# A change to a kernel

A Trainium2 kernel in raw Bass for eight cores. Each change is traced through the code before it is run; then its result is given, and at the end why.

## The inputs

From the reference program:

~~~python
kernel_name = 'mk_adaln_d1_jaxref_1024_bcaef6'
def setup_inputs(seed: int = 0):
    np.random.seed(seed)
    _w = jnp.asarray
    def _L0_attn_setup():
        import jax, jax.numpy as jnp
        import numpy as np
        B, S, H = (8, 1024, 1024)
        HEADS = 8
        HD = H // HEADS
        LAMBDA_INIT = 0.8
        LN_EPS = 1e-05
        key = jax.random.key(seed)
        ks = jax.random.split(key, 16)
        xavier = float(np.sqrt(6.0 / (H + H)))
        inp = {'hidden_states': jax.random.normal(ks[0], (B, S, H), dtype=jnp.float32), 'Wq': jax.random.uniform(ks[1], (H, H), jnp.float32, -xavier, xavier), 'bq': jnp.zeros((H,), jnp.float32), 'Wk': jax.random.uniform(ks[2], (H, H), jnp.float32, -xavier, xavier), 'bk': jnp.zeros((H,), jnp.float32), 'Wv': jax.random.uniform(ks[3], (H, H), jnp.float32, -xavier, xavier), 'bv': jnp.zeros((H,), jnp.float32), 'Wo': jax.random.uniform(ks[4], (H, H), jnp.float32, -xavier, xavier), 'bo': jnp.zeros((H,), jnp.float32), 'lambda_q1': 0.02 * jax.random.normal(ks[5], (HD,), jnp.float32), 'lambda_k1': 0.02 * jax.random.normal(ks[6], (HD,), jnp.float32), 'lambda_q2': 0.02 * jax.random.normal(ks[7], (HD,), jnp.float32), 'lambda_k2': 0.02 * jax.random.normal(ks[8], (HD,), jnp.float32), 'ln_w': jnp.ones((H,), jnp.float32), 'ln_b': jnp.zeros((H,), jnp.float32)}
        return inp
    _L0_attn_in = _L0_attn_setup()
    def _L0_ffn_setup():
        import jax, jax.numpy as jnp
        import numpy as np
        N_EMBD = 1024
        N_STATE = 4096
        key = jax.random.key(seed)
        k_x, k_w1, k_b1, k_w2, k_b2 = jax.random.split(key, 5)
        x = jax.random.normal(k_x, (4, 2048, N_EMBD), dtype=jnp.float32)
        w1 = jax.random.normal(k_w1, (N_EMBD, N_STATE), dtype=jnp.float32) * (1.0 / np.sqrt(N_EMBD))
        b1 = jax.random.normal(k_b1, (N_STATE,), dtype=jnp.float32) * 0.02
        w2 = jax.random.normal(k_w2, (N_STATE, N_EMBD), dtype=jnp.float32) * (1.0 / np.sqrt(N_STATE))
        b2 = jax.random.normal(k_b2, (N_EMBD,), dtype=jnp.float32) * 0.02
        return {'x': x, 'w1': w1, 'b1': b1, 'w2': w2, 'b2': b2}
    _L0_ffn_in = _L0_ffn_setup()
    _L0_c = _w((lambda *s: np.random.randn(*s).astype(np.float32) * 0.05)(8, 1024))
    _L0_wmod = _w((lambda *s: np.random.randn(*s).astype(np.float32) * 0.05)(1024, 6 * 1024) * (1024 ** -0.5))
    _d = {
        "L0_attn_hidden_states": _L0_attn_in["hidden_states"],
        "L0_attn_Wq": _L0_attn_in["Wq"],
        "L0_attn_bq": _L0_attn_in["bq"],
        "L0_attn_Wk": _L0_attn_in["Wk"],
        "L0_attn_bk": _L0_attn_in["bk"],
        "L0_attn_Wv": _L0_attn_in["Wv"],
        "L0_attn_bv": _L0_attn_in["bv"],
        "L0_attn_Wo": _L0_attn_in["Wo"],
        "L0_attn_bo": _L0_attn_in["bo"],
        "L0_attn_lambda_q1": _L0_attn_in["lambda_q1"],
        "L0_attn_lambda_k1": _L0_attn_in["lambda_k1"],
        "L0_attn_lambda_q2": _L0_attn_in["lambda_q2"],
        "L0_attn_lambda_k2": _L0_attn_in["lambda_k2"],
        "L0_attn_ln_w": _L0_attn_in["ln_w"],
        "L0_attn_ln_b": _L0_attn_in["ln_b"],
        "L0_ffn_w1": _L0_ffn_in["w1"],
        "L0_ffn_b1": _L0_ffn_in["b1"],
        "L0_ffn_w2": _L0_ffn_in["w2"],
        "L0_ffn_b2": _L0_ffn_in["b2"],
        "L0_c": _L0_c,
        "L0_wmod": _L0_wmod,
    }
    _x0 = _d["L0_attn_hidden_states"]
    _d["L0_attn_hidden_states"] = jax.random.normal(jax.random.fold_in(jax.random.key(seed), 1), (8, 4096, 1024), dtype=_x0.dtype)
    del _x0
    return _d
~~~

## The kernel

This version passes the check below. Parts that the changes do not touch are left out, as marked.

~~~python
import itertools
import numpy as np
from contextlib import ExitStack
import concourse.bass as bass
import concourse.mybir as mybir
from concourse.bass_utils import run_bass_kernel_spmd
F32 = mybir.dt.float32
BF16 = mybir.dt.bfloat16
AF = mybir.ActivationFunctionType
ALU = mybir.AluOpType
AXX = mybir.AxisListType.X
B, S, H, HEADS, HD, FF = 8, 4096, 1024, 8, 128, 4096
NT = S // 128
KT = H // 128
MT = FF // 128
CW = 512
NC = S // CW
QCW = 1024
NQC = S // QCW
NSEG = HEADS * NQC
NG = NSEG * NT
EPS = 1e-5
ISQ = float(1.0 / np.sqrt(HD))
LAMBDA_INIT = 0.8
OUT_SCALE = 1.0 - LAMBDA_INIT
NEG_HALF_LN_HD = float(-0.5 * np.log(HD))
R0 = 16512
RV = R0 + 65536
RW = RV + 33024
SL = [RW + 32768, RW + 49152, RW + 65536]
EX = SL[2] + 16384
AO = EX + 6144
SQ = AO + 4096
STG = SQ + 2048
CN = STG + 16384
C_C, C_BQ, C_BK, C_LNW, C_LNB, C_B1, C_L = 0, 8, 16, 24, 32, 40, 72
ORDER = [(h, qc) for h in range(6) for qc in range(NQC)]
ORDER += [(h, qc) for qc in range(NQC) for h in (6, 7)]
AVJ = [(0, 0), (0, 129), (0, 258), (1, 0), (1, 129), (1, 258), (2, 0), (2, 129)]
LAG = 3
class Waits:
    def __init__(self, engine):
        self.engine = engine
        self.passed = {}
    def wait_ge(self, sem, value):
        if self.passed.get(sem.name, 0) < value:
            self.engine.wait_ge(sem, value)
            self.passed[sem.name] = value
def use(atoms, after, before=()):
    return list(before), list(atoms), list(after)
def proj_use(h, c, w, after):
    return use([[("proj", h, c, w, kt)] for kt in range(KT)], [("proj_out", h, c, w)] + after)
def proj_uses(h, between):
    for c in range(NC):
        yield proj_use(h, c, 0, [] if c else [("square", h, c, 0)])
        if c:
            yield use([[("norm", h, c - 1)]], [("norm_out", h, c - 1), ("square", h, c, 0)])
        yield proj_use(h, c, 1, [("square", h, c, 1)])
        yield from between.get(c, ())
    yield use([[("norm", h, NC - 1)]], [("norm_out", h, NC - 1), ("bound_a", h)])
def bound_uses(h):
    yield use([[("bound_t", h)]], [("bound_t_out", h)])
    yield use([[("bound_b", h)]], [])
def mod2_use(j):
    load = [("mod2_load", j + 1)] if j < 7 else []
    atoms = [[("mod2", j, i, kt) for i in (i2, i2 + 1) for kt in range(KT)] for i2 in (0, 2)]
    return use(atoms, load + [("mod2_out", j)])
def head_uses(h):
    between = {1: [mod2_use(2 * h)], 5: [mod2_use(2 * h + 1)]} if h < 4 else {}
    if h >= 1:
        between[0] = bound_uses(h + 1)
    yield from proj_uses(h + 2, between)
def fold_uses():
    for ch in range(2):
        for i in range(2):
            yield use([[("wo_fold", ch, i, kt)] for kt in range(KT)],
                      [("wo_fold_out", ch, i, n) for n in range(KT if i else 1)])
def tile_uses(t):
    def more(n, *steps):
        return list(steps) if t + n < NT else []
    def back(n, *steps):
        return list(steps) if t >= n else []
    n = 3 if t >= NT - 10 else 2
    yield use([[("wo", t, 0, kt)] for kt in range(KT)],
              [("wo_out", t, 0)] + more(1, ("xg", t + 1))
              + back(1, ("norm2", t - 1), ("h2_store", t - 1)) + more(2, ("x_load", t + 2)))
    yield use([[("wo", t, 1, kt)] for kt in range(KT)],
              [("wo_out", t, 1)] + more(n, ("aoT_load", t + n), ("aoR_load", t + n))
              + [("x1_store", t)]
              + more(1, ("ao_stats", t + 1)) + [("x1_stats", t)])
FOLD_IT = 24 * NT + 14
TILE_IT = 26 * NT + 13
AT = {0: [("mod2_load", 0)], 24 * NT: [("wo_load",)],
      26 * NT + 2: [("aoR_load", 0), ("aoT_load", 0), ("aoR_load", 1), ("aoT_load", 1),
                   ("x_load", 0), ("x_load", 1), ("xg", 0)],
      TILE_IT - 2: [("ao_stats", 0)],
      30 * NT + 8: [("h2_load", 0)], 30 * NT + 20: [("h2_mod", 0)]}
for _n in range(16):
    AT[4 * NT + 16 + 34 * _n] = AT.get(4 * NT + 16 + 34 * _n, []) + [("cast", _n)]
for _n in range(8):
    AT[24 * NT + 40 + 8 * _n] = AT.get(24 * NT + 40 + 8 * _n, []) + [("w1_load", _n)]
class Filler:
    def __init__(self, steps):
        self.steps, self.todo = steps, []
        self.atoms = self.after = None
        self.pause, self.credit, self.end = 0, 0.0, 0
    def give(self, uses, end):
        self.todo += uses
        self.end = end
    def left(self):
        return sum(len(a) for _, a, _ in self.todo) + len(self.atoms or ())
    def begin(self):
        before, self.atoms, self.after = self.todo.pop(0)
        self.atoms = list(self.atoms)
        self.steps.extend(before)
    def atom(self):
        self.steps.extend(self.atoms.pop(0))
        if not self.atoms:
            self.steps.extend(self.after)
            self.atoms = None
            self.pause = 2
    def half(self, half, keep=False, least=0):
# ... lines 123 to 125 left out
        if self.atoms is None:
            if not self.todo or keep and len(self.todo[0][1]) == 1:
                return
        room = max(1.0, self.end - half - 2.0 * len(self.todo))
        self.credit = min(2.0, self.credit + self.left() / room)
        n = max(least, int(self.credit))
        for _ in range(n):
            if self.atoms is None:
                if self.pause or not self.todo:
                    break
                self.begin()
            if keep and len(self.atoms) == 1:
                break
            self.credit -= 1.0
            self.atom()
    def rest(self):
        while self.todo or self.atoms:
            if self.atoms is None:
                self.begin()
            self.atom()
        self.pause = 0
def stages():
    steps = []
    fill = Filler(steps)
    tiles = list(range(NT))
    for g in range(NG + 2):
        pos = g % NT
        steps.extend(AT.get(g, ()))
        if g < 24 * NT and g % (NQC * NT) == 0:
            fill.give(head_uses(g // (NQC * NT)), 2 * (g + NQC * NT) - 8)
        elif g == 24 * NT:
            fill.give(bound_uses(7), 2 * FOLD_IT)
        elif g == FOLD_IT:
            fill.give(fold_uses(), 2 * TILE_IT - 30)
        elif g >= TILE_IT and (g - TILE_IT) % 8 == 0 and g < NG - 8:
            fill.give(tile_uses(tiles.pop(0)), 2 * g + 16)
        border = pos < 4 and g >= 4
        if g < NG:
            steps.append(("qk", g))
            fill.half(2 * g, border and pos >= 1, 2 if border and pos == 2 else 0)
        if g == NG:
            steps.append(("avp", g - 2))
        elif g < NG and pos in (1, 3) and g > 1:
            steps.append(("avp", g - 3))
        elif g < NG and pos >= 4:
            steps.append(("av", g - 2))
        if g < NG:
            fill.half(2 * g + 1, border and pos in (1, 2), 1 if border and pos in (0, 2) else 0)
    fill.rest()
    steps.append(("att_end",))
    steps += [("aoT_load", NT - 8), ("aoR_load", NT - 8), ("w2_load", 0), ("w2_load", 1)]
    mt = 0
    for t in tiles:
        if t == NT - 8:
            steps += [("up", 0, n) for n in range(mt, mt + 4)]
            mt += 4
        for _, atoms, after in tile_uses(t):
            for a in atoms:
# ... lines 184 to 191 left out
USE_OF = {"proj": 4, "norm": 3, "bound_t": 2, "bound_b": 2, "mod2": 2, "wo_fold": 3, "wo": 3}
def bank_uses(steps):
# ... lines 194 to 196 left out
    for s in steps:
# ... lines 198 to 206 left out
        n_by[by] += 1
        uses[key] = (len(uses), bank, by, n_by[by], last.get(bank))
        last[bank] = key
    return uses, n_by
def build_nc():
    nc = bass.Bass("TRN2", target_bir_lowering=False)
    def din(name, shape):
        return nc.dram_tensor(name, shape, F32, kind="ExternalInput").ap()
    x_d = din("x", [S, H])
    Wq_d, Wk_d = din("Wq", [H, H]), din("Wk", [H, H])
    Wv_d, Wo_d = din("Wv", [H, H]), din("Wo", [H, H])
    bq_d, bk_d, bv_d, bo_d = (din(n, [H]) for n in ("bq", "bk", "bv", "bo"))
    lq1_d, lk1_d, lq2_d, lk2_d = (din(n, [HD]) for n in ("lq1", "lk1", "lq2", "lk2"))
    lnw_d, lnb_d = din("lnw", [H]), din("lnb", [H])
    w1_d, b1_d = din("w1", [H, FF]), din("b1", [FF])
    w2_d, b2_d = din("w2", [FF, H]), din("b2", [H])
    c_d, wmod_d = din("c", [H]), din("wmod", [H, 6 * H])
    out_d = nc.dram_tensor("out", [S, H], F32, kind="ExternalOutput").ap()
    ao_scr = nc.dram_tensor("ao_scr", [S, H], BF16, kind="Internal").ap()
    x1_scr = nc.dram_tensor("x1_scr", [S, H], F32, kind="Internal").ap()
    g_scr = nc.dram_tensor("g_scr", [2, H], F32, kind="Internal").ap()
    h2_scr = nc.dram_tensor("h2_scr", [S, H], BF16, kind="Internal").ap()
    w1b = nc.dram_tensor("w1b", [H, FF], BF16, kind="Internal").ap()
    w2b = nc.dram_tensor("w2b", [FF, H], BF16, kind="Internal").ap()
    root = ExitStack()
    def at(name, n, dt, off, parts=128):
        return nc.alloc_sbuf_tensor_at(name, [parts, n], dt, offset=off)
    hT = at("hT", KT * S, BF16, R0)
    w1_sb = at("w1_sb", KT * FF, BF16, R0)
    wv_st = at("wv_st", KT * H, F32, RV)
    v_aug = at("v_aug", NT * 516, BF16, RV)
    w2q = [at("w2q%d" % i, 8 * H, BF16, o) for i, o in enumerate((SL[0], SL[1], RW, RW + 16384))]
    W01 = [at("W01_%d" % i, KT * 256, BF16, RW + 4096 * i) for i in range(2)]
    Wre = [at("Wre%d" % i, KT * 768, BF16, RW + 8192 + 12288 * i) for i in range(2)]
    Wo_sb = at("Wo_sb", KT * H, BF16, RW)
    g_sb = [at("g%d" % i, CW, BF16, RV + 1024 * i) for i in range(MT)]
    wm1 = at("wm1", KT * 2048, BF16, SL[0])
    kS = [at("kS%d" % i, S, BF16, SL[i]) for i in range(3)]
    qS = [at("qS%d" % i, S, BF16, SL[i] + 8192) for i in range(3)]
    xr = [at("xr%d" % i, H, F32, (SL[2] if i < 4 else RW + 8192 - 16384) + 4096 * i)
          for i in range(8)]
    rows = at("rows", 128, F32, EX, parts=76)
    ident_f = at("ident_f", 128, F32, EX + 512)
    iota_t = at("iota_t", 128, F32, EX + 1024)
# ... lines 251 to 276 left out
    def const(name, n, dt):
        size = -(-n * (2 if dt == BF16 else 4) // 32) * 32
        t = at(name, n, dt, cn_off[0])
        cn_off[0] += size
        return t
# ... lines 282 to 308 left out
    sc = [root.enter_context(nc.psum_tensor("sc%d" % i, [128, 1024], F32)) for i in range(2)]
    bk = [root.enter_context(nc.psum_tensor("bk%d" % i, [128, 512], F32)) for i in range(4)]
    def bank(i):
        if i < 4:
            return sc[i // 2][:, (i % 2) * 512:(i % 2 + 1) * 512]
        return bk[i - 4][:, :]
    def bank_bf(i):
        return bank(i).bitcast(BF16)
    def sem(name):
        return root.enter_context(nc.semaphore(name))
    d_vec, d_bv, d_wa, d_wb, d_wo, d_ga, d_bo = (
        sem("d_" + n) for n in ("vec", "bv", "wa", "wb", "wo", "ga", "bo"))
    d_wm = [sem("d_wm%d" % i) for i in range(4)]
    d_x = [sem("d_x%d" % i) for i in range(8)]
    d_wv = [sem("d_wv%d" % i) for i in range(4)]
    d_wms = sem("d_wms")
    d_g = [sem("d_g%d" % i) for i in range(2)]
    d_ao = [sem("d_ao%d" % i) for i in range(2)]
    d_ar = [sem("d_ar%d" % i) for i in range(2)]
    d_xo = [sem("d_xo%d" % i) for i in range(3)]
    d_xs = [sem("d_xs%d" % i) for i in range(3)]
    d_at = [sem("d_at%d" % i) for i in range(3)]
    d_h2 = [sem("d_h2_%d" % i) for i in range(3)]
    d_c = [sem("d_cast%d" % i) for i in range(2)]
    d_w1 = [sem("d_w1_%d" % i) for i in range(8)]
    d_w2 = [sem("d_w2_%d" % i) for i in range(4)]
    d_hf = [sem("d_hf%d" % i) for i in range(2)]
    d_xf = [sem("d_xf%d" % i) for i in range(4)]
    d_so = [sem("d_so%d" % i) for i in range(4)]
    s_const = sem("const")
    s_ident = sem("ident")
    p_start, v_start, a_start = sem("p_start"), sem("v_start"), sem("a_start")
    v_bn, v_mv, a_ln, a_rs, g_nm = (sem(n) for n in ("v_bn", "v_mv", "a_ln", "a_rs", "g_nm"))
    v_h, a_h = sem("v_h"), sem("a_h")
    p_T, v_hT, a_hT = sem("p_T"), sem("v_hT"), sem("a_hT")
    p_qk1, a_qk1, g_sq1, p_nm1 = (sem(n) for n in ("p_qk1", "a_qk1", "g_sq1", "p_nm1"))
    v_nk, p_bt = sem("v_nk"), sem("p_bt")
    v_wvc, p_v, v_v, g_ones = sem("v_wvc"), sem("p_v"), sem("v_v"), sem("g_ones")
    v_b0, v_b1, a_b2, p_b3, a_b4, v_b5 = (sem("bnd%d" % i) for i in range(6))
    p_sc, a_exp, p_av01, p_av, v_rec, v_av = (
        sem(n) for n in ("p_sc", "a_exp", "p_av01", "p_av", "v_rec", "v_av"))
    p_use, v_use, a_use = sem("p_use"), sem("v_use"), sem("a_use")
    v_sq, v_tg, v_gate, v_lnr, v_gab, v_ga = (
        sem(n) for n in ("v_sq", "v_tg", "v_gate", "v_lnr", "v_gab", "v_ga"))
    v_aos, v_mB, g_rB = sem("v_aos"), sem("v_mB"), sem("g_rB")
    v_x1s, v_mC, g_rC, g_rt = sem("v_x1s"), sem("v_mC"), sem("g_rC"), sem("g_rt")
    g_xg, v_h2 = sem("g_xg"), sem("v_h2")
    g_wf, v_wo = sem("g_wf"), sem("v_wo")
    v_hm, g_gbb, g_xb, p_u, a_u, p_y, v_y, v_f = (
        sem(n) for n in ("v_hm", "g_gbb", "g_xb", "p_u", "a_u", "p_y", "v_y", "v_f"))
    steps = stages()
    uses, n_by = bank_uses(steps)
    use_sem = {"D": v_use, "A": a_use}
    def done_pe(key):
        return uses[key][0] + 1
    def emptied(key):
        return use_sem[uses[key][2]], uses[key][3]
    last_proj = ("proj", 7, NC - 1, 1)
    def wait_x1(e, t):
        e.wait_ge(*emptied(("wo", t, 1)))
    def wait_hT(e, c, kt):
        if kt < 2:
            e.wait_ge(v_hT, c + 1)
        else:
            e.wait_ge(a_hT, 3 * c + kt // 2)
    def wait_h(e, t):
        c, i = t // 4, t % 4
        if i < 2:
            e.wait_ge(v_h, 2 * c + i + 1)
        else:
            e.wait_ge(a_h, 2 * c + i - 1)
    def wait_kq(e, h, what, c):
        if h < 2:
            e.wait_ge(a_qk1, 4 * c + 2 * h + what + 1)
        else:
            s, n = emptied(("proj", h, c, what))
            e.wait_ge(s, n)
    def wait_use(e, key):
        e.wait_ge(p_use, done_pe(key))
    def wait_bank(e, key):
        before = uses[key][4]
        b = uses[key][1]
        if before is not None:
            s, n = emptied(before)
            e.wait_ge(s, n)
        elif b == 7:
            e.wait_ge(a_b4, 2)
        else:
            e.wait_ge(a_exp, NG)
# ... lines 398 to 401 left out
    def seg_of(g):
        return ORDER[g // NT]
    def av_out(m, b):
        n = 3 if b < 2 else 2
        return n, bk[b][:, 0:129 * n].rearrange("p (j c) -> p j c", c=129)
    def tensor_program(tensor):
        pe = Waits(tensor)
        def mm(out, lhsT, rhs, start, stop):
            return tensor.matmul(out, lhsT, rhs, start=start, stop=stop, skip_group_check=True)
# ... lines 411 to 416 left out
        def transposes(c):
            pe.wait_ge(v_h, 2 * c + 2)
            pe.wait_ge(a_h, 2 * c + 2)
            for kp in range(4):
                b = kp
                if c and kp == 0:
                    pe.wait_ge(v_hT, c)
                elif c:
                    pe.wait_ge(a_hT, 3 * (c - 1) + kp)
                if b in (2, 3) and c > LAG + 1:
                    pe.wait_ge(v_v, 4 * (c - LAG - 1))
                for k2 in range(2):
# ... lines 429 to 434 left out
        def norms(c):
            for h in range(2):
                for w in range(2):
                    n = 4 * c + 2 * h + w
                    pe.wait_ge(g_sq1, n + 1)
                    if c == 0:
                        pe.wait_ge(v_start, 6)
                    for i in range(4):
                        col = NT * w + 4 * c + i
                        ins = mm(bank(6 + h)[:, col:col + 1], sqA[2 * h + w][:, i * 128:(i + 1) * 128],
                                 ones64[:, 0:1], True, True)
                    ins.then_inc(p_nm1, 1)
        def bound_t(h, b):
            return mm(bank(b)[0:2, 128:256], nk2[h % 2][:, 0:2], ident_b[:, :], True, True)
        def bound_b(h, b):
            return mm(bank(b)[:, 256:257], p2m7[0:2, :], bnd[h % 2][0:2, 2:3], True, True)
        def qk_first(c, h):
            for w in range(2):
                n = 4 * c + 2 * h + w
                b = 4 + w
                if n >= 2:
                    pe.wait_ge(a_qk1, n - 1)
                pe.wait_ge(d_wa, 32)
                for kt in range(KT):
                    wait_hT(pe, c, kt)
                    i = mm(bank(b), W01[w][:, kt * 256 + h * 128:kt * 256 + (h + 1) * 128],
                           hT[:, kt * S + c * CW:kt * S + (c + 1) * CW], kt == 0, kt == KT - 1)
                i.then_inc(p_qk1, 1)
# ... lines 463 to 503 left out
        def av_bank(g, b):
            h, qc = seg_of(g)
            kt = g % NT
            for j in range(3 * b, min(3 * b + 3, 8)):
                off = AVJ[j][1]
                i = mm(bk[b][:, off:off + 129], expT[g % 4][:, j * 128:(j + 1) * 128],
                       v_aug[:, kt * 516 + (h % 4) * 129:kt * 516 + (h % 4 + 1) * 129],
                       kt == 0 and off == 0, kt == NT - 1)
            if b == 2:
                i.then_inc(p_av, 1)
            elif kt == NT - 1:
                i.then_inc(p_av01, 1)
        def up(b, mt):
            n = MT * b + mt
            pe.wait_ge(v_hm, b + 1)
            if b == 0:
                pe.wait_ge(d_w1[mt // 4], 16)
            if n >= 3:
                pe.wait_ge(a_u, n - 2)
            else:
                pe.wait_ge(a_exp, NG)
            for kt in range(KT):
                i = mm(bank(n % 3), w1_sb[:, kt * FF + mt * 128:kt * FF + (mt + 1) * 128],
                       h2F[b % 2][:, kt * CW:(kt + 1) * CW], kt == 0, kt == KT - 1)
            i.then_inc(p_u, 1)
        def down(b):
            parts = ((0, 16), (16, 24), (24, MT)) if b == 0 else ((0, MT),)
            for four in range(2):
                for k0, k1 in parts:
                    for i4 in range(4):
                        n = 8 * b + 4 * four + i4
                        i, ch = (n // 2) % 4, n % 2
                        if k0 == 0 and n >= 4:
                            pe.wait_ge(v_y, n - 3)
                        for kt in range(k0, k1):
                            pe.wait_ge(a_u, MT * b + kt + 1)
                            pe.wait_ge(d_w2[kt // 8], 16)
                            ins = mm(bank(3 + n % 4), g_sb[kt][:, i * 128:(i + 1) * 128],
                                     w2q[kt // 8][:, kt % 8 * H + ch * 512:kt % 8 * H + (ch + 1) * 512],
                                     kt == 0, kt == MT - 1)
                        if k1 == MT:
                            ins.then_inc(p_y, 1)
        for step in steps:
# ... lines 547 to 613 left out
            elif kind == "mod2":
                _, j, i, kt = step
                if kt == 0 and i == 0:
                    wait_bank(pe, step[:2])
                    pe.wait_ge(d_wms, 16 * (j + 1))
# ... lines 619 to 622 left out
            elif kind == "wo_fold":
                _, ch, i, kt = step
                if kt == 0:
                    wait_bank(pe, step[:3])
# ... lines 627 to 633 left out
            elif kind == "wo":
# ... lines 635 to 637 left out
                if kt == 0:
                    wait_bank(pe, key)
                    pe.wait_ge(d_at[t % 3], 16 * (t // 3 + 1))
                    pe.wait_ge(v_wo, 2 * KT)
                i = mm(bank(b), aoT[t % 3][:, kt * 128:(kt + 1) * 128],
                       Wo_sb[:, kt * H + ch * 512:kt * H + (ch + 1) * 512], kt == 0, kt == KT - 1)
# ... lines 644 to 656 left out
        def act(out, in_, fn, bias=0.0, scale=1.0):
            return scalar.activation(out, in_, fn, bias=bias, scale=scale)
# ... lines 659 to 663 left out
        def rstd(c):
            mvv = mvA[c % 2][:, :].rearrange("p (i s) -> p i s", s=2)
            sa.wait_ge(v_mv, 4 * c + 4)
            sa.wait_ge(s_const, 2)
            act(rsA[c % 2][:, :], mvv[:, :, 1], AF.Ln, bias=eps_c[:, 0:1]).then_inc(a_ln, 1)
            sa.wait_ge(a_ln, c + 1)
            act(rsA[c % 2][:, :], rsA[c % 2][:, :], AF.Exp, scale=-0.5).then_inc(a_rs, 1)
        def norm(c):
            sa.wait_ge(g_nm, 2 * c + 2)
            if c:
                sa.wait_ge(p_T, 4 * c)
            for i in (2, 3):
                act(h_bf[i][:, :], xr[(4 * c + i) % 8][:, :], AF.Identity,
                    bias=nmA[c % 2][:, i:i + 1], scale=rsA[c % 2][:, i:i + 1]).then_inc(a_h, 1)
        def hT_out(c):
            for kp in range(1, 4):
                b = kp
                sa.wait_ge(p_T, 4 * c + kp + 1)
                sa.wait_ge(v_start, 6)
                for k2 in range(2):
                    kt = 2 * kp + k2
                    i = act(hT[:, kt * S + c * CW:kt * S + (c + 1) * CW],
                            bank_bf(b)[:, k2 * 512:(k2 + 1) * 512], AF.Identity,
                            bias=saT[:, kt:kt + 1], scale=caT[:, kt:kt + 1])
                i.then_inc(a_hT, 1)
        def qk_out(c, h):
            for w, (dst, col) in enumerate(((kS[h], C_BK), (qS[h], C_BQ))):
                sa.wait_ge(p_qk1, 4 * c + 2 * h + w + 1)
                act(dst[:, c * CW:(c + 1) * CW], bank(4 + w), AF.Identity,
                    bias=vecT[:, col + h:col + h + 1]).then_inc(a_qk1, 1)
# ... lines 694 to 706 left out
        def bound_ln(h):
            sa.wait_ge(v_b1, h + 1)
            act(bnd[h % 2][0:2, 2:3], bnd[h % 2][0:2, 1:2], AF.Ln).then_inc(a_b2, 1)
        def bound_exp(h, b):
            return act(bnd[h % 2][:, 3:4], bank(b)[:, 256:257], AF.Exp, bias=nhl_c[:, 0:1], scale=64.0)
# ... lines 712 to 716 left out
        def gelu(b, mt):
            n = MT * b + mt
            sa.wait_ge(p_u, n + 1)
            act(g_sb[mt][:, :], bank(n % 3), AF.Gelu,
                bias=vecT[:, C_B1 + mt:C_B1 + mt + 1]).then_inc(a_u, 1)
        for step in steps:
# ... lines 723 to 742 left out
    def vector_program(vector):
        ve = Waits(vector)
        def tt(out, a, b, op):
            return vector.tensor_tensor(out, a, b, op)
        def ts(out, a, s1, s2, op0, op1=None):
            if op1 is None:
                return vector.tensor_scalar(out, a, s1, None, op0)
            return vector.tensor_scalar(out, a, s1, s2, op0, op1)
        def stt(out, a, s, b, op0, op1):
            return vector.scalar_tensor_tensor(out, a, s, b, op0, op1)
# ... lines 753 to 768 left out
        def stats(c, tiles):
            for i in tiles:
                t = 4 * c + i
                x = xr[t % 8]
                ve.wait_ge(d_x[t % 8], 16 * (t // 8 + 1))
                vector.bn_stats(bst[:, 12 * i:12 * i + 6], x[:, 0:512])
                vector.bn_stats(bst[:, 12 * i + 6:12 * i + 12], x[:, 512:1024]).then_inc(v_bn, 1)
                ve.wait_ge(v_bn, t + 1)
                vector.bn_aggr(mvA[c % 2][:, 2 * i:2 * i + 2],
                               bst[:, 12 * i:12 * i + 12]).then_inc(v_mv, 1)
        def norm(c):
            ve.wait_ge(a_rs, c + 1)
            if c:
                ve.wait_ge(p_T, 4 * c)
            for i in range(2):
                ts(h_bf[i][:, :], xr[(4 * c + i) % 8][:, :], mvA[c % 2][:, 2 * i:2 * i + 1],
                   rsA[c % 2][:, i:i + 1], ALU.subtract, ALU.mult).then_inc(v_h, 1)
        def hT_out(c):
            ve.wait_ge(p_T, 4 * c + 1)
            ve.wait_ge(v_start, 6)
            for kt in range(2):
                i = ts(hT[:, kt * S + c * CW:kt * S + (c + 1) * CW],
                       bank_bf(0)[:, kt * 512:(kt + 1) * 512], caT[:, kt:kt + 1],
                       saT[:, kt:kt + 1], ALU.mult, ALU.add)
            i.then_inc(v_hT, 1)
        def wv_combine(q):
            ve.wait_ge(d_wv[q], 16)
            ve.wait_ge(v_start, 4)
            for kt in (2 * q, 2 * q + 1):
                stt(Wvc[:, kt * CW:(kt + 1) * CW], wvv[:, kt, CW:H], lamneg[:, 0:1],
                    wvv[:, kt, 0:CW], ALU.mult, ALU.add).then_inc(v_wvc, 1)
        def v_out(c, tiles=range(4)):
            ve.wait_ge(v_start, 5)
            for i in tiles:
                t = 4 * c + i
                ve.wait_ge(p_v, t + 1)
                tt(v_aug[:, t * 516:(t + 1) * 516].rearrange("p (j c) -> p j c", j=4)[:, :, 0:128],
                   bank(2 + i % 2).rearrange("p (j c) -> p j c", j=4),
                   bveff[:, :].rearrange("p (j c) -> p j c", j=4), ALU.add).then_inc(v_v, 1)
        def part_max(h, norms):
            vector.reduce_max(nk2[h % 2][:, 0:2], norms.rearrange("p (w n) -> p w n", w=2),
                              axis=AXX).then_inc(v_nk, 1)
        def bound_max(h, b):
            return vector.reduce_max(bnd[h % 2][0:2, 0:1], bank(b)[0:2, 128:256], axis=AXX)
        def bound_clamp(h):
            r = h % 2
            ts(bnd[r][0:2, 1:2], bnd[r][0:2, 0:1], 1e-30, None, ALU.max).then_inc(v_b1, 1)
# ... lines 816 to 857 left out
        def row_stats(o, src, mv, s_bn, s_mv, n):
            vector.bn_stats(bst[:, o:o + 6], src[:, 0:512])
            vector.bn_stats(bst[:, o + 6:o + 12], src[:, 512:1024]).then_inc(s_bn, 1)
            ve.wait_ge(s_bn, n)
            vector.bn_aggr(mv[:, :], bst[:, o:o + 12]).then_inc(s_mv, 1)
        def modulate(b):
            ve.wait_ge(d_hf[b % 2], 16 * (b // 2 + 1))
            for kt in range(KT):
                v = h2F[b % 2][:, kt * CW:(kt + 1) * CW]
                i = ts(v, v, cbT[:, kt:kt + 1], sbT[:, kt:kt + 1], ALU.mult, ALU.add)
            i.then_inc(v_hm, 1)
        n_gab = 0
        for step in steps:
            kind = step[0]
            if kind == "avp" and step[1] % NT:
                m = step[1] // NT
                for b in range(3):
# ... lines 875 to 887 left out
            elif kind == "proj_out":
                _, h, c, w = step
                key = ("proj", h, c, w)
                dst, col = ((kS[h % 3], C_BK), (qS[h % 3], C_BQ))[w]
                cs = slice(c * CW, (c + 1) * CW)
                wait_use(ve, key)
                if h >= 3:
                    ve.wait_ge(p_sc, NT * NQC * (h - 2))
                ts(dst[:, cs], bank(7), vecT[:, col + h:col + h + 1], None, ALU.add).then_inc(v_use, 1)
            elif kind == "square":
                _, h, c, w = step
                dst = (kS, qS)[w][h % 3]
                cs = slice(c * CW, (c + 1) * CW)
                ve.wait_ge(*emptied(("proj", h, c, w)))
                if (h, c) != (2, 0):
                    wait_use(ve, ("norm", h, c - 1) if c else ("norm", h - 1, NC - 1))
                tt(sqF[w][:, :], dst[:, cs], dst[:, cs], ALU.mult).then_inc(v_sq, 1)
            elif kind == "norm_out":
                _, h, c = step
# ... lines 907 to 950 left out
                    ts(ln_r[i][:, :].rearrange("p (k n) -> p k n", k=KT),
                       vecT[:, col:col + 8].unsqueeze(2).to_broadcast([128, KT, 128]), f, None,
                       ALU.mult).then_inc(v_lnr, 1)
            elif kind == "wo_fold_out":
                _, ch, i, kt = step
                key = ("wo_fold", ch, i)
                cs = slice(ch * 512, (ch + 1) * 512)
                wait_use(ve, key)
                if i == 0:
                    ve.wait_ge(d_bo, 16)
                    ve.wait_ge(d_ga, 16)
                    tt(gabo[:, cs], bank(7), gabo[:, cs], ALU.add).then_inc(v_use, 1)
                    ve.wait_ge(*emptied(key))
                    n_gab += 1
                    tt(gabo[:, cs], gabo[:, cs], ga_b[:, cs], ALU.mult).then_inc(v_gab, 1)
                    ve.wait_ge(v_gab, n_gab)
                    ts(ga_b[:, cs], ga_b[:, cs], OUT_SCALE, None, ALU.mult).then_inc(v_ga, 1)
                else:
                    w = Wo_sb[:, kt * H + ch * 512:kt * H + (ch + 1) * 512]
                    if kt == 0:
                        ve.wait_ge(v_ga, ch + 1)
                        tt(mg[:, :], bank(7), ga_b[:, cs], ALU.mult).then_inc(v_use, 1)
                        ve.wait_ge(*emptied(key))
                    ve.wait_ge(g_wf, KT * ch + kt + 1)
                    stt(w, wf[kt % 2][:, :], vecT[:, C_LNW + kt:C_LNW + kt + 1], mg[:, :],
                        ALU.mult, ALU.subtract).then_inc(v_wo, 1)
            elif kind == "ao_stats":
                t = step[1]
                ve.wait_ge(d_ar[t % 2], 16 * (t // 2 + 1))
                row_stats(24 * (t % 2), aoR[t % 2], mvB[t % 4], v_aos, v_mB, t + 1)
            elif kind == "x1_stats":
                t = step[1]
                wait_x1(ve, t)
                row_stats(24 * (t % 2) + 12, xo[t % 3], mvC[t % 4], v_x1s, v_mC, t + 1)
            elif kind == "wo_out":
                _, t, ch = step
                key = ("wo", t, ch)
                cs = slice(ch * 512, (ch + 1) * 512)
                wait_use(ve, key)
                ve.wait_ge(g_rB, t + 1)
                ve.wait_ge(g_xg, t + 1)
                stt(xo[t % 3][:, cs], bank(uses[key][1]), rsB[t % 4][:, 0:1], xo[t % 3][:, cs],
                    ALU.mult, ALU.add).then_inc(v_use, 1)
            elif kind == "norm2":
# ... lines 995 to 1004 left out
        for t in range(NT):
            if t % 4 == 0 and 4 <= t < NT - 4:
                modulate(t // 4 + 1)
            for ch in range(2):
                n = 2 * t + ch
                cs = slice(ch * 512, (ch + 1) * 512)
                ve.wait_ge(p_y, n + 1)
                tt(yt[ch][:, :], bank(3 + n % 4), gb_b[:, cs], ALU.mult).then_inc(v_y, 1)
                ve.wait_ge(v_y, n + 1)
                ve.wait_ge(g_xb, t + 1)
                tt(x1f[t % 4][:, cs], x1f[t % 4][:, cs], yt[ch][:, :], ALU.add).then_inc(v_f, 1)
    def gpsimd_program(gpsimd):
        po = Waits(gpsimd)
        gpsimd.iota(iota_t[:, :], pattern=[[-1, 128]], base=0, channel_multiplier=1,
                    allow_small_or_imprecise_dtypes=True).then_inc(s_const, 1)
        gpsimd.memset(p2m7[:, :], 2.0 ** -7)
        gpsimd.memset(ones64[:, :], 1.0)
        gpsimd.memset(eps_c[:, :], EPS)
        gpsimd.memset(nh_c[:, :], -0.5)
        gpsimd.memset(nhl_c[:, :], NEG_HALF_LN_HD).then_inc(s_const, 1)
        for j in range(4):
            if j == 3:
                for i in range(2):
                    gpsimd.dma_start(W01[i][:, :].rearrange("p (k n) -> p k n", k=KT),
                                     Wkqd[i][:, :, 0:256]).then_inc(d_wa, 16)
            gpsimd.dma_start(wm1v[:, :, j * 512:(j + 1) * 512],
                             wmod_d[:, j * 512:(j + 1) * 512].rearrange("(k p) n -> p k n", p=128)
                             ).then_inc(d_wm[j], 16)
        def rstd(c):
            mvv = mvA[c % 2][:, :].rearrange("p (i s) -> p i s", s=2)
            po.wait_ge(a_rs, c + 1)
            gpsimd.tensor_tensor(nmA[c % 2][:, :], mvv[:, :, 0], rsA[c % 2][:, :],
                                 ALU.mult).then_inc(g_nm, 1)
            po.wait_ge(g_nm, 2 * c + 1)
            gpsimd.tensor_scalar(nmA[c % 2][:, :], nmA[c % 2][:, :], -1.0, None,
                                 ALU.mult).then_inc(g_nm, 1)
        def squares(c, h):
            for w, dst in enumerate((kS[h], qS[h])):
                n = 4 * c + 2 * h + w
                src = dst[:, c * CW:(c + 1) * CW]
                po.wait_ge(a_qk1, n + 1)
                if c:
                    po.wait_ge(p_nm1, n - 3)
                gpsimd.tensor_tensor(sqA[2 * h + w][:, :], src, src, ALU.mult).then_inc(g_sq1, 1)
        rstd(0)
        rstd(1)
        for c in range(NC):
            squares(c, 0)
            squares(c, 1)
            if c + 2 < NC:
                rstd(c + 2)
        po.wait_ge(v_wvc, KT)
        gpsimd.memset(v_aug[:, :].rearrange("p (t c) -> p t c", c=129)[:, :, 128:129],
                      1.0).then_inc(g_ones, 1)
        po.wait_ge(v_h, 2 * NC)
        po.wait_ge(a_h, 2 * NC)
        for i in range(2):
            gpsimd.dma_start(Wre[i][:, :].rearrange("p (k n) -> p k n", k=KT),
                             Wkqd[i][:, :, 256:H]).then_inc(d_wb, 16)
        n_rt = 0
        for step in steps:
            kind = step[0]
            if kind == "mod2_load":
                j = step[1]
                col = (3 * H, 4 * H, 2 * H, 5 * H)[j // 2] + (j % 2) * 512
                if j:
                    wait_use(po, ("mod2", j - 1))
                else:
                    po.wait_ge(p_T, 4 * NC)
                gpsimd.dma_start(wms[:, :].rearrange("p (k n) -> p k n", k=KT),
                                 wmod_d[:, col:col + 512].rearrange("(k p) n -> p k n", p=128)
                                 ).then_inc(d_wms, 16)
            elif kind == "wo_load":
                wait_use(po, last_proj)
                gpsimd.dma_start(Wo_sb[:, :].rearrange("p (k n) -> p k n", k=KT),
                                 Wo_d[:, :].rearrange("(k p) n -> p k n", p=128)).then_inc(d_wo, 16)
            elif kind == "cast":
                n = step[1]
                rows_of = slice(128 * (n % 8), 128 * (n % 8 + 1))
                if n < 8:
                    gpsimd.dma_start(w1b[rows_of, :], w1_d[rows_of, :]).then_inc(d_c[0], 16)
                else:
                    gpsimd.dma_start(w2b[512 * (n - 8):512 * (n - 7), :].rearrange("(p k) n -> p (k n)", k=4),
                                     w2_d[512 * (n - 8):512 * (n - 7), :].rearrange("(p k) n -> p (k n)", k=4)
                                     ).then_inc(d_c[1], 16)
            elif kind == "xg":
                t = step[1]
                po.wait_ge(d_xo[t % 3], 16 * (t // 3 + 1))
                po.wait_ge(v_ga, 2)
                gpsimd.tensor_tensor(xo[t % 3][:, :], xo[t % 3][:, :], gabo[:, :],
                                     ALU.add).then_inc(g_xg, 1)
            elif kind == "wo_fold_out" and step[2] == 1:
                _, ch, _, kt = step
                n = KT * ch + kt
                po.wait_ge(d_wo, 16)
                po.wait_ge(v_ga, ch + 1)
                wait_use(po, last_proj)
                if n >= 2:
                    po.wait_ge(v_wo, n - 1)
                gpsimd.tensor_tensor(wf[kt % 2][:, :], Wo_sb[:, kt * H + ch * 512:kt * H + (ch + 1) * 512],
                                     ga_b[:, ch * 512:(ch + 1) * 512], ALU.mult).then_inc(g_wf, 1)
            elif kind == "ao_stats":
                t = step[1]
                po.wait_ge(v_mB, t + 1)
                gpsimd.tensor_scalar(rsB[t % 4][:, :], mvB[t % 4][:, 1:2], EPS, None,
                                     ALU.add).then_inc(g_rt, 1)
                n_rt += 1
                po.wait_ge(g_rt, n_rt)
                gpsimd.tensor_tensor(rsB[t % 4][:, :], rsB[t % 4][:, :], nh_c[:, :],
                                     ALU.pow).then_inc(g_rB, 1)
            elif kind == "x1_stats":
                t = step[1]
                po.wait_ge(v_mC, t + 1)
                gpsimd.tensor_scalar(rsC[t % 4][:, :], mvC[t % 4][:, 1:2], EPS, None,
                                     ALU.add).then_inc(g_rt, 1)
                n_rt += 1
                po.wait_ge(g_rt, n_rt)
                gpsimd.tensor_tensor(rsC[t % 4][:, :], rsC[t % 4][:, :], nh_c[:, :],
                                     ALU.pow).then_inc(g_rC, 1)
        po.wait_ge(d_ga, 32)
        po.wait_ge(d_bo, 32)
        gpsimd.tensor_tensor(gbb2[:, :], gbb2[:, :], gb_b[:, :], ALU.mult).then_inc(g_gbb, 1)
        po.wait_ge(g_gbb, 1)
        for t in range(NT):
            po.wait_ge(d_xf[t % 4], 16 * (t // 4 + 1))
            gpsimd.tensor_tensor(x1f[t % 4][:, :], x1f[t % 4][:, :], gbb2[:, :],
                                 ALU.add).then_inc(g_xb, 1)
    def sync_program(sync):
        sp = Waits(sync)
        for off, n, d in ((C_C, 8, c_d), (C_BQ, 8, bq_d), (C_BK, 8, bk_d), (C_LNW, 8, lnw_d),
                          (C_LNB, 8, lnb_d), (C_B1, 32, b1_d)):
            sync.dma_start(rows[off:off + n, :], d[:].rearrange("(k p) -> k p", p=128)).then_inc(d_vec, 16)
        for i, d in enumerate((lq1_d, lk1_d, lq2_d, lk2_d)):
            sync.dma_start(rows[C_L + i:C_L + i + 1, :], d[None, :]).then_inc(d_vec, 16)
        def x_first(c):
            for i in range(4):
                t = 4 * c + i
                if t >= 8:
                    wait_h(sp, t - 8)
                if c:
                    sp.wait_ge(d_wm[3], 16)
                sync.dma_start(xr[t % 8][:, :], x_d[t * 128:(t + 1) * 128, :]).then_inc(d_x[t % 8], 16)
        x_first(0)
        x_first(1)
        for c in range(2, NC):
            x_first(c)
            if c in (4, 5):
                for q in (2 * c - 8, 2 * c - 7):
                    sync.dma_start(wvv[:, 2 * q:2 * q + 2, :],
                                   Wvd[:, 2 * q:2 * q + 2, :]).then_inc(d_wv[q], 16)
        def h2_load(b):
            for t in range(4 * b, 4 * b + 4):
                sp.wait_ge(d_h2[t % 3], 16 * (t // 3 + 1))
            if b >= 2:
                sp.wait_ge(p_u, MT * (b - 1))
            elif b == 1:
                sp.wait_ge(p_av, NG)
                for m in (NSEG - 2, NSEG - 1):
                    sp.wait_ge(d_ao[m % 2], 16 * (m // 2 + 1))
            else:
                sp.wait_ge(p_sc, 24 * NT)
            sync.dma_start_transpose(h2F[b % 2][:, :].rearrange("p (k n) -> p k n", k=KT),
                                     h2_scr[b * CW:(b + 1) * CW, :]).then_inc(d_hf[b % 2], 16)
        for step in steps:
            kind = step[0]
            if kind == "avp" and step[1] % NT:
                m = step[1] // NT
                h, qc = ORDER[m]
                sp.wait_ge(v_av, 3 * m + 3)
                sync.dma_start(ao_scr[qc * QCW:(qc + 1) * QCW, h * 128:(h + 1) * 128]
                               .rearrange("(j p) d -> p j d", p=128),
                               ao_ch[m % 2][:, :].rearrange("p (j d) -> p j d", j=8)
                               ).then_inc(d_ao[m % 2], 16)
            elif kind == "mod2_out" and step[1] >= 4:
                j = step[1]
                sp.wait_ge(v_gate, j - 3)
                sync.dma_start(g_scr[j // 2 - 2, (j % 2) * 512:(j % 2 + 1) * 512]
                               .rearrange("(i p) -> p i", p=128), tg[0][:, :],
                               allow_slow_non_contiguous=True).then_inc(d_g[j % 2], 16)
            elif kind == "wo_load":
                wait_use(sp, ("mod2", 7))
                for i in range(2):
                    sp.wait_ge(d_g[i], 16)
                sync.dma_start(ga_b[:, :], g_scr[0, :].partition_broadcast(128)).then_inc(d_ga, 16)
                sync.dma_start(gabo[:, :], bo_d[:].partition_broadcast(128)).then_inc(d_bo, 16)
            elif kind in ("aoR_load", "aoT_load"):
                t = step[1]
                rows_of = slice(t * 128, (t + 1) * 128)
                for m in (24 + 2 * (t // 8), 25 + 2 * (t // 8)):
                    sp.wait_ge(d_ao[m % 2], 16 * (m // 2 + 1))
                sp.wait_ge(p_sc, 24 * NT)
                if kind == "aoR_load":
                    if t >= 2:
                        sp.wait_ge(v_aos, t - 1)
                    sync.dma_start(aoR[t % 2][:, :], ao_scr[rows_of, :]).then_inc(d_ar[t % 2], 16)
                else:
                    if t >= 3:
                        wait_use(sp, ("wo", t - 3, 1))
                    else:
                        wait_use(sp, ("norm", 7, NC - 1))
                    sync.dma_start_transpose(aoT[t % 3][:, :].rearrange("p (k n) -> p k n", k=KT),
                                             ao_scr[rows_of, :]).then_inc(d_at[t % 3], 16)
            elif kind == "x_load":
                t = step[1]
                wait_use(sp, last_proj)
                if t == 2:
                    sp.wait_ge(v_wo, 2 * KT)
                if t >= 3:
                    sp.wait_ge(d_xs[t % 3], 16 * (t // 3))
                    sp.wait_ge(v_h2, t - 2)
                sync.dma_start(xo[t % 3][:, :], x_d[t * 128:(t + 1) * 128, :]).then_inc(d_xo[t % 3], 16)
            elif kind == "x1_store":
                t = step[1]
                wait_x1(sp, t)
                sync.dma_start(x1_scr[t * 128:(t + 1) * 128, :], xo[t % 3][:, :]).then_inc(d_xs[t % 3], 16)
            elif kind == "h2_store":
                t = step[1]
                sp.wait_ge(v_h2, t + 1)
                sync.dma_start(h2_scr[t * 128:(t + 1) * 128, :], h2[t % 3][:, :]).then_inc(d_h2[t % 3], 16)
            elif kind == "h2_load":
                h2_load(step[1])
            elif kind == "w1_load":
                n = step[1]
                cs = slice(n * 512, (n + 1) * 512)
                wait_use(sp, last_proj)
                sp.wait_ge(d_c[0], 128)
                sync.dma_start(w1_sb[:, :].rearrange("p (k f) -> p k f", k=KT)[:, :, cs],
                               w1b[:, :].rearrange("(k p) f -> p k f", p=128)[:, :, cs]
                               ).then_inc(d_w1[n], 16)
            elif kind == "w2_load":
                n = step[1]
                sp.wait_ge(d_c[1], 128)
                if n < 2:
                    sp.wait_ge(p_sc, NG)
                elif n == 2:
                    wait_use(sp, ("wo", NT - 1, 1))
                else:
                    sp.wait_ge(v_h2, NT)
                    for t in range(NT - 3, NT):
                        sp.wait_ge(d_xs[t % 3], 16 * (t // 3 + 1))
                sync.dma_start(w2q[n][:, :].rearrange("p (k n) -> p k n", k=8),
                               w2b[:, :].rearrange("(k p) n -> p k n", p=128)[:, 8 * n:8 * n + 8, :]
                               ).then_inc(d_w2[n], 16)
        for t in range(NT - 3, NT):
            sp.wait_ge(d_h2[t % 3], 16 * (t // 3 + 1))
        for j in (6, 7):
            sp.wait_ge(d_g[j % 2], 32)
        sp.wait_ge(v_use, n_by["D"])
        sync.dma_start(gb_b[:, :], g_scr[1, :].partition_broadcast(128)).then_inc(d_ga, 16)
        sync.dma_start(gbb2[:, :], b2_d[:].partition_broadcast(128)).then_inc(d_bo, 16)
        def x1_load(t):
            if t >= 4:
                sp.wait_ge(d_so[t % 4], 16 * (t // 4))
            sync.dma_start(x1f[t % 4][:, :], x1_scr[t * 128:(t + 1) * 128, :]).then_inc(d_xf[t % 4], 16)
        h2_load(1)
        for b in range(NC):
            for i in range(4):
# ... lines 1262 to 1267 left out
                sp.wait_ge(v_f, 2 * t + 2)
                sync.dma_start(out_d[t * 128:(t + 1) * 128, :], x1f[t % 4][:, :]).then_inc(d_so[t % 4], 16)
            if b + 2 < NC:
                h2_load(b + 2)
        for t in range(NT - 4, NT):
            sp.wait_ge(d_so[t % 4], 16 * (t // 4 + 1))
    with nc.Block() as block:
        block.sync(sync_program)
        block.gpsimd(gpsimd_program)
        block.tensor(tensor_program)
        block.scalar(scalar_program)
# ... lines 1279 to 1281 left out
_NC_CACHE = None
def kernel(**inputs):
    global _NC_CACHE
    if _NC_CACHE is None:
        _NC_CACHE = build_nc()
# ... lines 1287 to 1311 left out
    for b in range(B):
        m = dict(shared)
        m["x"] = np.ascontiguousarray(x[b])
        m["c"] = np.ascontiguousarray(c[b])
        in_maps.append(m)
    res = run_bass_kernel_spmd(nc, in_maps, core_ids=list(range(B)))
    out = np.stack([np.asarray(r["out"]) for r in res.results], axis=0).astype(np.float32)
# ... lines 1319 to 1324 left out
~~~

## The check

Each version is built for the chip and then run in the instruction-level simulator with its race detector on. The run must end, and the outputs must be finite and agree with the reference within bounds. A version can fail by a data race, a semaphore race, a deadlock, NaN or inf, wrong values, a read of memory that it has not written, or a refusal by the build. The simulator fills memory that was never written with NaN and refuses most reads of bytes that still belong to an earlier tile.

## Change 1, to the kernel above

~~~diff
--- before.py
+++ after.py
@@ -74,7 +74,8 @@
     for ch in range(2):
         for i in range(2):
             yield use([[("wo_fold", ch, i, kt)] for kt in range(KT)],
-                      [("wo_fold_out", ch, i, n) for n in range(KT if i else 1)])
+                      [("wo_fold_out", ch, i, 0)] + [("later", ("wo_fold_out", ch, 1, n)) for n in range(1, KT)
+                                             if i])
 def tile_uses(t):
     def more(n, *steps):
         return list(steps) if t + n < NT else []
@@ -95,10 +96,10 @@
                    ("x_load", 0), ("x_load", 1), ("xg", 0)],
       TILE_IT - 2: [("ao_stats", 0)],
       30 * NT + 8: [("h2_load", 0)], 30 * NT + 20: [("h2_mod", 0)]}
-for _n in range(16):
-    AT[4 * NT + 16 + 34 * _n] = AT.get(4 * NT + 16 + 34 * _n, []) + [("cast", _n)]
+for _n in range(32):
+    AT[4 * NT + 16 + 19 * _n] = AT.get(4 * NT + 16 + 19 * _n, []) + [("cast", _n)]
 for _n in range(8):
-    AT[24 * NT + 40 + 8 * _n] = AT.get(24 * NT + 40 + 8 * _n, []) + [("w1_load", _n)]
+    AT[24 * NT + 40 + 24 * _n] = AT.get(24 * NT + 40 + 24 * _n, []) + [("w1_load", _n)]
 class Filler:
     def __init__(self, steps):
         self.steps, self.todo = steps, []
@@ -148,6 +149,7 @@
     steps = []
     fill = Filler(steps)
     tiles = list(range(NT))
+    later = []
     for g in range(NG + 2):
         pos = g % NT
         steps.extend(AT.get(g, ()))
@@ -156,9 +158,13 @@
         elif g == 24 * NT:
             fill.give(bound_uses(7), 2 * FOLD_IT)
         elif g == FOLD_IT:
-            fill.give(fold_uses(), 2 * TILE_IT - 30)
+            fill.give(fold_uses(), 2 * (26 * NT - 12))
         elif g >= TILE_IT and (g - TILE_IT) % 8 == 0 and g < NG - 8:
             fill.give(tile_uses(tiles.pop(0)), 2 * g + 16)
+        later += [s[1] for s in steps if s[0] == "later"]
+        steps[:] = [s for s in steps if s[0] != "later"]
+        if later and pos >= 4:
+            steps.append(later.pop(0))
         border = pos < 4 and g >= 4
         if g < NG:
             steps.append(("qk", g))
@@ -226,7 +232,6 @@
     x1_scr = nc.dram_tensor("x1_scr", [S, H], F32, kind="Internal").ap()
     g_scr = nc.dram_tensor("g_scr", [2, H], F32, kind="Internal").ap()
     h2_scr = nc.dram_tensor("h2_scr", [S, H], BF16, kind="Internal").ap()
-    w1b = nc.dram_tensor("w1b", [H, FF], BF16, kind="Internal").ap()
     w2b = nc.dram_tensor("w2b", [FF, H], BF16, kind="Internal").ap()
     root = ExitStack()
     def at(name, n, dt, off, parts=128):
@@ -329,7 +334,7 @@
     d_xs = [sem("d_xs%d" % i) for i in range(3)]
     d_at = [sem("d_at%d" % i) for i in range(3)]
     d_h2 = [sem("d_h2_%d" % i) for i in range(3)]
-    d_c = [sem("d_cast%d" % i) for i in range(2)]
+    d_c = sem("d_cast")
     d_w1 = [sem("d_w1_%d" % i) for i in range(8)]
     d_w2 = [sem("d_w2_%d" % i) for i in range(4)]
     d_hf = [sem("d_hf%d" % i) for i in range(2)]
@@ -969,6 +974,8 @@
                     w = Wo_sb[:, kt * H + ch * 512:kt * H + (ch + 1) * 512]
                     if kt == 0:
                         ve.wait_ge(v_ga, ch + 1)
+                        if ch:
+                            ve.wait_ge(v_wo, KT)
                         tt(mg[:, :], bank(7), ga_b[:, cs], ALU.mult).then_inc(v_use, 1)
                         ve.wait_ge(*emptied(key))
                     ve.wait_ge(g_wf, KT * ch + kt + 1)
@@ -1079,14 +1086,16 @@
                 gpsimd.dma_start(Wo_sb[:, :].rearrange("p (k n) -> p k n", k=KT),
                                  Wo_d[:, :].rearrange("(k p) n -> p k n", p=128)).then_inc(d_wo, 16)
             elif kind == "cast":
+                rs = slice(128 * step[1], 128 * (step[1] + 1))
+                gpsimd.dma_start(w2b[rs, :].rearrange("(p k) n -> p (k n)", k=4),
+                                 w2_d[rs, :].rearrange("(p k) n -> p (k n)", k=4)).then_inc(d_c, 16)
+            elif kind == "w1_load":
                 n = step[1]
-                rows_of = slice(128 * (n % 8), 128 * (n % 8 + 1))
-                if n < 8:
-                    gpsimd.dma_start(w1b[rows_of, :], w1_d[rows_of, :]).then_inc(d_c[0], 16)
-                else:
-                    gpsimd.dma_start(w2b[512 * (n - 8):512 * (n - 7), :].rearrange("(p k) n -> p (k n)", k=4),
-                                     w2_d[512 * (n - 8):512 * (n - 7), :].rearrange("(p k) n -> p (k n)", k=4)
-                                     ).then_inc(d_c[1], 16)
+                cs = slice(n * 512, (n + 1) * 512)
+                wait_use(po, last_proj)
+                gpsimd.dma_start(w1_sb[:, :].rearrange("p (k f) -> p k f", k=KT)[:, :, cs],
+                                 w1_d[:, :].rearrange("(k p) f -> p k f", p=128)[:, :, cs]
+                                 ).then_inc(d_w1[n], 16)
             elif kind == "xg":
                 t = step[1]
                 po.wait_ge(d_xo[t % 3], 16 * (t // 3 + 1))
@@ -1223,17 +1232,9 @@
                 sync.dma_start(h2_scr[t * 128:(t + 1) * 128, :], h2[t % 3][:, :]).then_inc(d_h2[t % 3], 16)
             elif kind == "h2_load":
                 h2_load(step[1])
-            elif kind == "w1_load":
-                n = step[1]
-                cs = slice(n * 512, (n + 1) * 512)
-                wait_use(sp, last_proj)
-                sp.wait_ge(d_c[0], 128)
-                sync.dma_start(w1_sb[:, :].rearrange("p (k f) -> p k f", k=KT)[:, :, cs],
-                               w1b[:, :].rearrange("(k p) f -> p k f", p=128)[:, :, cs]
-                               ).then_inc(d_w1[n], 16)
             elif kind == "w2_load":
                 n = step[1]
-                sp.wait_ge(d_c[1], 128)
+                sp.wait_ge(d_c, 16 * 32)
                 if n < 2:
                     sp.wait_ge(p_sc, NG)
                 elif n == 2:
~~~

### Trace

1. The hunks, in order.
 - `fold_uses`: fold steps n = 1..7 of i = 1 become wrapped `("later", ...)` steps.
 - `AT`: 32 casts at 144+19n; eight `w1_load` at 808+24n.
 - `stages`: a `later` list, the fold end moved to 2*(26*NT-12), and a drain of one step per iteration at pos >= 4.
 - `w1b` is removed, and `d_c` becomes one semaphore.
 - Vector: a wait on `v_wo` >= KT before `mg` is rewritten for ch = 1.
 - Gpsimd: a cast moves 128 rows of w2; `w1_load` moves here and reads `w1_d` directly.
 - Sync: `w1_load` is removed; `w2_load` waits `d_c` >= 512.

2. Wrapped steps. For i = 0 the list is `[("wo_fold_out", ch, 0, 0)]`, since the filter `if i` drops the rest. For i = 1 it is n = 0 plus seven wrapped steps n = 1..7. Could a `later` tuple reach an engine program? Each g runs `later += [s[1] ...]` and then `steps[:] = [...]`. The slice assignment keeps the list object that `Filler` holds as `self.steps`. Tuples appended by a `half` of iteration g are lifted at g+1. A tuple would survive only if the fold ran into the very last iterations, which step 3 settles.

3. Timing by hand. NT = 32, NG = 1024, FOLD_IT = 782, TILE_IT = 845. The fold is given at half 1564 with end 1640: four uses of eight atoms, 32 in all. Room at first is 1640-1564-8 = 68, a rate near 0.47 per half. The start of `half`, which handles `pause`, is left out; a pause of two costs about two halves per use. The second use (ch 0, i 1) therefore closes near half 1602, g = 800 or 801. The border at g = 800..803 forces a few atoms and shifts this by little. The last use (ch 1, i 1) closes near half 1636 to 1640, g = 818 to 820. Past the end, room clamps to 1 and the credit reaches 2, so the fold cannot drag on.

4. Order of ch 0 and ch 1. Would `("wo_fold_out", 1, 1, 0)` come before the last ch 0 step? Vector would then wait on `v_wo` >= 8 with increments still behind it in its own queue, a hang. From g = 801 the drain is held at pos 1..3 and resumes at g = 804: steps n = 1..7 go out at 804..810. Sixteen more atoms remain when the second use closes, and they cannot finish before about 818. Roughly eight iterations of margin remain, so eight `v_wo` increments precede the wait.

5. The ch 1 tail. Lifted at about 819 to 821, the seven steps go out by about 827. Should the close slip to 825, four of the steps would fall after the hold at 832..835, in 836 onward, and still end before 845. The consumer `pe.wait_ge(v_wo, 2 * KT)` belongs to `("wo", 0, 0, 0)`, given at 845. Vector's `wo_out` of tile 0 is later still. `x_load` of t = 2, which waits 2*KT, is emitted inside tile 0. No waiter stands ahead of its increments in one queue.

6. The wf ring. Gpsimd uses n = 8*ch+kt and waits `v_wo` >= n-1 from n = 2. At n = 2, `wf[0]` is rewritten after `v_wo` = 1, which is its read at n = 0. At n = 8, it waits 7, whose last read is kt = 6 of `wf[0]`. At n = 15, it waits 14, covering n = 13 in `wf[1]`. Vector waits `g_wf` >= n+1. Both programs walk the same list, so the numbering agrees.

7. `mg` and `ga_b` live longer now. `mg` for ch 0 is read until kt = 7; the ch 1 write follows `ve.wait_ge(v_wo, KT)`, which closes that overwrite. Between them, `("wo_fold_out", 1, 0, 0)` writes only the ch 1 columns of `ga_b` and `gabo`, while gpsimd reads `ga_b` at ch 0; the columns are disjoint. The `mg` write is awaited through `emptied(key)` at kt = 0, and the later stt steps follow that wait. The bank 7 release stays at kt = 0, so the order of `v_use` increments is unchanged. `bank_uses` is partly left out, but the steps with n >= 1 carry no `v_use`.

8. Wo_sb. Vector overwrites columns of ch 0 while the Tensor engine may be reading for ch 1. The writes are `kt * H + ch * 512` to `+ 512`, columns 0..511 of each row block. The operands of the fold matmul are left out; the printed ch slices suggest 512..1023 for ch 1. The earlier code overlapped these same accesses.

9. Casts. Rows 128n..128n+127 for n = 0..31 cover 4096 rows of w2 exactly. The view is [32, 4096] on both sides, so the shapes match. The last is at 144+589 = 733. Each adds 16, 512 in total, and `sp.wait_ge(d_c, 16 * 32)` needs all of them. The DMA page of the Trainium skill warns about an intermediate total shared by several DMAs; here only the full total is waited for. Float32 to bf16 on gpsimd is legal, since the skill reserves casting DMAs for that queue.

10. `w1_load`. The destination view [128, 8, 512] matches the source `(k p) f -> p k f` at the same columns. That is the shape of the `wms` load, also a casting gpsimd DMA. Each n has its own `d_w1[n]`, raised once to 16 and read by `up` at mt // 4. `w1_sb` covers R0 to R0+65536, exactly `hT`. Does anything still read hT? `wait_use(po, last_proj)` demands completion of the last projection matmul, and matmuls complete in program order. The V projections, whose code is partly left out, belong to the first phase, ahead of it on that queue. The old `d_c[0]` wait guarded only the bytes of `w1b`, which no printed line now uses.

11. Waits lost on sync. The removed block made the sync queue pass `last_proj`. `x_load` calls `wait_use(sp, last_proj)` itself, `aoT_load` waits for `("norm", 7, 7)` or an earlier wo, and `aoR_load` and `h2_load(0)` wait `p_sc` >= 768. `w2_load` has its own `d_c`, `p_sc`, wo and `v_h2` waits. `Waits` records only values that were actually waited, so one of these is skipped only where sync has already waited for that value or a higher one.

12. Gpsimd blocking. `w1_load` first occurs at 808, after `wo_load` at 768 has already waited for `last_proj`, so it adds no new stall. The final one, at 976, comes before NG; `up(0, ...)` follows the main loop. The d_xo, v_mB and v_mC waits on gpsimd depend on nothing the new DMAs hold back. No cycle appears.

13. Forecast. Riskiest is the ch 1 rewrite of `mg` with ch 0's steps deferred: `ve.wait_ge(v_wo, KT)` orders it, and the drain at 804..810 supplies the eight increments before about 818. The moved w1 write is closed by `wait_use(po, last_proj)`. No fault was found; the remaining doubt lies in the omitted pause code and buffer aliases. The version is expected to pass.

Verdict before the run: it passes the check (chance of passing: 90 in 100).

### Result

The version passed the check.

## Why change 1 passed

A near version failed with a data race:

~~~text
RaceCondition: Single-core race (core 0)
WRITE(mg_135) without proper synchronization with prior op READ(mg_135) which is DVE instruction #640, but this WRITE is only synchronized with DVE instructions through #639.
Prior Instruction I-25869 : DVE TensorScalarPtr out=[dt.bfloat16@Wo_sb_55_set+7168:[[8192, 128], [1, 512]]] in=[dt.float32@wf1_134_set:[[512, 128], [1, 512]], dt.float32@vecT_157_set+31:[[76, 128], [1, 1]], dt.float32@mg_135_set:[[512, 128], [1, 512]]] op0=AluOpType.mult reverse0=False op1=AluOpType.subtract reverse1=False apply_transpose=False is_tensor_scalar_addr=False is_scalar_tensor_tensor=True is_tensor_tensor_scan=False negate_second_output=False  update:S[v_wo]++1
[cut]
~~~

From that version to this one:

~~~diff
--- before.py
+++ after.py
@@ -975,4 +975,6 @@
                     if kt == 0:
                         ve.wait_ge(v_ga, ch + 1)
+                        if ch:
+                            ve.wait_ge(v_wo, KT)
                         tt(mg[:, :], bank(7), ga_b[:, cs], ALU.mult).then_inc(v_use, 1)
                         ve.wait_ge(*emptied(key))
~~~

The easiest break is `mg`, a single buffer for both halves. With `n` = 1..7 deferred, the last ch 0 step still reads `mg` at kt = 7, while the ch 1 step rewrites it with `tt(mg[:, :], bank(7), ga_b[:, cs], ALU.mult)`. The line that holds is `if ch: ve.wait_ge(v_wo, KT)`: v_wo reaches 8 only when that kt = 7 step has completed.

The near version lacks only those two lines. Its message names a write of `mg_135` against a read by DVE instruction #640, whose output is `Wo_sb_55_set+7168`. That is 7 * 1024, so kt = 7 of ch 0, exactly the eighth v_wo increment. The write was ordered only through #639.

Before the change, all eight ch 0 steps stood ahead of `("wo_fold_out", 1, 0, 0)`, whose last instruction raises v_ga to 2, and `ve.wait_ge(v_ga, ch + 1)` therefore covered them. Deferral likely puts that step ahead of kt = 7, so v_ga no longer covers it. The message does not name #639.

The rule behind the message: a rewrite by DVE of what DVE itself has read needs a wait covering the last read, or an explicit drain between the two.

The trace in hindsight. The forecast was right. Step 7 decided it: it named the `mg` rewrite and `ve.wait_ge(v_wo, KT)`, and step 4 showed that the wait can be met. The trace did not say why `v_ga` had stopped covering the read.

Step 5 is false in "four of the steps would fall after the hold". A close at 825 is lifted at 826; 826..831 takes six, leaving one for 836. The conclusion stands. Step 13 is also off by one: the drain at 804..810 supplies seven increments, n = 1..7, and the eighth comes from n = 0, which is not wrapped and is emitted when the use closes.

Step 3 estimated around the omitted start of `half`. Step 8 rested on omitted fold operands, and step 10's "also a casting gpsimd DMA" on the unprinted dtype of `wms`. The pass settles the doubts over pause timing and aliases for the simulator only; no chip run is shown.

To carry over. When steps that read a single buffer are deferred past other work on the same engine, check whether the increment whose wait formerly covered the last read still comes after that read, or whether the next writer needs a wait on that reader's own semaphore.
